# A change to a kernel

A Trainium2 kernel in Tile for eight cores. Each change is traced through the code before it is run; then its result is given, and at the end why.

## The inputs

From the reference program:

~~~python
kernel_name = 'mk_sandwich_d1_jaxref_r8_f4ca7e'
~~~

The reference program's inputs, by name, type and shape, before any split over the cores:

~~~text
L0_attn_x: bfloat16 [8, 512, 128]
L0_attn_w_q: bfloat16 [16, 64, 128]
L0_attn_w_k: bfloat16 [16, 64, 128]
L0_attn_w_v: bfloat16 [16, 64, 128]
L0_attn_w_o: bfloat16 [1024, 128]
L0_ffn_wqkv: bfloat16 [2, 128, 1536]
L0_ffn_q_scale: bfloat16 [2, 64]
L0_ffn_k_scale: bfloat16 [2, 64]
L0_ffn_wo: bfloat16 [2, 512, 128]
L0_ffn_ln_g: bfloat16 [2, 128]
L0_ffn_ln_b: bfloat16 [2, 128]
L0_ffn_w1: bfloat16 [2, 128, 682]
L0_ffn_b1: bfloat16 [2, 682]
L0_ffn_w2: bfloat16 [2, 341, 128]
L0_ffn_b2: bfloat16 [2, 128]
~~~

## The kernel

This version passes the check below.

~~~python
import math
import numpy as np
import ml_dtypes
import concourse.bass as bass
from concourse import mybir
BF = mybir.dt.bfloat16
F32 = mybir.dt.float32
AF = mybir.ActivationFunctionType
OP = mybir.AluOpType
AX = mybir.AxisListType
T = 512
HID = 341
SET_E = "natural_log_exp_and_others"
SET_G = "gelu_and_others"
def input_shard_spec():
    return {"L0_attn_x": (("core_a", "core_b", "hbm"), None, None)}
def _const_mats():
    eye = np.eye(128, dtype=np.float64)
    cen = eye - 1.0 / 128
    cl = cen.copy()
    cl[64:] = 0
    cu = cen.copy()
    cu[:64] = 0
    ones = np.full((128, 128), 1.0 / 128)
    brow = np.zeros((128, 128))
    brow[0] = 1
    brow[32] = 1
    blk = np.zeros((128, 2))
    blk[:64, 0] = 1
    blk[64:, 1] = 1
    key = np.arange(128)[:, None]
    q = np.arange(64)[None, :]
    ok = (key - q >= 0) & (key - q <= 64)
    m = np.where(ok, 0.0, -1e30)
    m_first = np.where(ok & (key >= 64), 0.0, -1e30)
    std = np.concatenate([m, m] * 4, axis=1)
    first = np.concatenate([m_first, m] * 4, axis=1)
    el = eye.copy()
    el[64:] = 0
    eu = eye.copy()
    eu[:64] = 0
    a = np.concatenate([eye, cen, ones, blk], axis=1)
    b = np.concatenate([cl, cu, brow, std, first, el, eu], axis=1)
    return a.astype(ml_dtypes.bfloat16), b.astype(ml_dtypes.bfloat16)
def _rope_tables():
    dh = 64
    half = np.arange(0, dh, 2, dtype=np.float32)
    inv = (1.0 / 10000.0 ** (half / dh)).astype(np.float32)
    t = np.arange(T, dtype=np.float32)
    fr = t[:, None] * inv[None, :]
    fr = np.concatenate([fr, fr], axis=-1).astype(np.float64)
    base = ((half + 0.4 * dh) / (1.4 * dh)).astype(np.float64)
    power = (t.astype(np.float64) - T // 2) / 32.0
    sc = base[None, :] ** power[:, None]
    sc = np.concatenate([sc, sc], axis=-1)
    sgn = np.where(np.arange(dh) < 32, -1.0, 1.0)
    a = np.stack([np.cos(fr) * sc, np.cos(fr) / sc], axis=1)
    b = np.stack([np.sin(fr) * sc * sgn, np.sin(fr) / sc * sgn], axis=1)
    a = a.reshape(4, 128, 2, 64).transpose(1, 0, 2, 3).reshape(128, 512)
    b = b.reshape(4, 128, 2, 64).transpose(1, 0, 2, 3).reshape(128, 512)
    return np.concatenate([a, b], axis=1).astype(np.float32)
def kernel(tc, ins, outs):
    nc = tc.nc
    PS = bass.MemoryType.PSUM
    x = ins["L0_attn_x"]
    out = outs[0]
    ca, cb = _const_mats()
    ca_d = nc.inline_tensor(ca, name="const_a")
    cb_d = nc.inline_tensor(cb, name="const_b")
    rope_d = nc.inline_tensor(_rope_tables(), name="const_rope")
    nosync = mybir.DependencyInfo(mybir.DependencyClass.NoSync, mybir.DependencyReason.DATA)
    with (
        tc.tile_pool(name="cst", bufs=1) as cst,
        tc.tile_pool(name="wk", bufs=4) as wk,
        tc.tile_pool(name="pp", bufs=6) as pp,
        tc.tile_pool(name="psM", bufs=8, space=PS) as psM,
    ):
        phase = {"load": None, "insts": []}
        def new_phase(table):
            ld = nc.scalar.preload_act_table_set(table)
            for i in phase["insts"]:
                tc.add_manual_dep(ld.ins, i.ins.name, nosync, reason="table order")
            phase["load"], phase["insts"] = ld, [ld]
        def act(o, i, f, **kw):
            r = nc.scalar.activation(o, i, f, **kw)
            if phase["load"] is not None:
                tc.add_manual_dep(r.ins, phase["load"].ins.name, nosync, reason="table order")
            phase["insts"].append(r)
            return r
        def M(name="psm"):
            return psM.tile([128, 512], F32, name=name, tag="M")
        xT = cst.tile([128, T], BF, name="xT")
        wT = [cst.tile([128, 1024], BF, name=f"w{i}T") for i in range(3)]
        cat = cst.tile([128, ca_d.shape[1]], BF, name="cat")
        cbt = cst.tile([128, cb_d.shape[1]], BF, name="cbt")
        rope = cst.tile([128, 2, 4, 2, 64], F32, name="rope")
        nc.scalar.dma_start(out=cat[:], in_=ca_d[:, :])
        nc.sync.dma_start_transpose(out=xT[:].unsqueeze(1), in_=x[0])
        for wt, nm in zip(wT, ("L0_attn_w_q", "L0_attn_w_k", "L0_attn_w_v")):
            nc.sync.dma_start_transpose(out=wt[:].unsqueeze(1), in_=ins[nm][:, :, :].flatten_outer_dims())
        new_phase(SET_E)
        eye = cat[:, 0:128]
        cen = cat[:, 128:256]
        ones = cat[:, 256:384]
        blk = cat[:, 384:386]
        cen_l = cbt[:, 0:128]
        cen_u = cbt[:, 128:256]
        brow = cbt[:, 256:384]
        m_std = cbt[:, 384:896]
        m_first = cbt[:, 896:1408]
        eye_l = cbt[:, 1408:1536]
        eye_u = cbt[:, 1536:1664]
        wqkv = cst.tile([128, 2, 1536], BF, name="wqkv")
        qk_s = cst.tile([128, 2, 2, 64], BF, name="qk_s")
        wo1 = cst.tile([128, 8, 128], BF, name="wo1")
        wo = cst.tile([128, 2, 4, 128], BF, name="wo")
        w1 = cst.tile([128, 2, 2 * HID], BF, name="w1")
        w2 = cst.tile([128, 2, 3, 128], BF, name="w2")
        b1r = cst.tile([1, 2, 2 * HID], BF, name="b1r")
        vecs = cst.tile([128, 3, 2], BF, name="vecs")
        w1g = cst.tile([128, 2, 6, 128], BF, name="w1g")
        b1z = cst.tile([128, 2, 6, 128], BF, name="b1z")
        V1 = cst.tile([128, 4, 16, 65], BF, name="V1")
        VO = cst.tile([128, 2, 4, 8, 65], BF, name="VO")
        VE = cst.tile([128, 2, 4, 8, 65], BF, name="VE")
        QK = cst.tile([128, 2, 8, 64 + T], BF, name="QK")
        OTL = cst.tile([128, 2, 4, T], BF, name="OTL")
        UT = cst.tile([128, 2, 3, T], BF, name="UT")
        XS = [cst.tile([128, T + 1], BF, name=f"XS{i}") for i in range(4)]
        eps = cst.tile([128, 1], F32, name="eps")
        lnb = cst.tile([128, 1], F32, name="lnb")
        nc.vector.memset(eps[:], 1e-5)
        mhalf = cst.tile([128, 2], F32, name="mhalf")
        nc.vector.memset(mhalf[:], -0.5)
        nc.vector.memset(lnb[:], 0.5 * 17 * math.log(2.0))
        nc.gpsimd.memset(V1[:, :, :, 64:65], 1.0)
        nc.gpsimd.memset(w2[64:128, :, 2], 0.0)
        for t_ in XS:
            nc.gpsimd.memset(t_[:], 0.0)
        nc.vector.memset(b1z[:], 0.0)
        nc.vector.memset(w1g[:, :, 2:6:3, 85:128], 0.0)
        sp = nc.sync.dma_start
        sp(out=wo1[:], in_=ins["L0_attn_w_o"][:, :].rearrange("(k p) d -> p k d", p=128))
        sp(out=wqkv[:, 0], in_=ins["L0_ffn_wqkv"][0])
        sp(out=cbt[:], in_=cb_d[:, :])
        sp(out=rope[:].rearrange("p a b c d -> p (a b c d)"), in_=rope_d[:, :])
        for i, nm in enumerate(("L0_ffn_q_scale", "L0_ffn_k_scale")):
            sp(out=qk_s[:, :, i, :], in_=ins[nm][:, :].partition_broadcast(128))
        with nc.allow_non_contiguous_dma(reason="small vectors"):
            sp(out=wo[:], in_=ins["L0_ffn_wo"][:, :, :].rearrange("l (k p) d -> p l k d", p=128))
            for i, nm in enumerate(("L0_ffn_ln_g", "L0_ffn_ln_b", "L0_ffn_b2")):
                sp(out=vecs[:, i, :], in_=ins[nm][:, :].rearrange("l p -> p l"), allow_slow_non_contiguous=True)
            sp(out=w1[:], in_=ins["L0_ffn_w1"][:, :, :].rearrange("l c n -> c l n"))
            sp(out=b1r[:], in_=ins["L0_ffn_b1"][:, :].unsqueeze(0))
            for l in range(2):
                sp(out=w2[:, l, 0:2], in_=ins["L0_ffn_w2"][l][0:256].rearrange("(k p) d -> p k d", p=128))
            sp(out=w2[:85, :, 2], in_=ins["L0_ffn_w2"][:, 256:341].rearrange("l p d -> p l d"))
            sp(out=wqkv[:, 1], in_=ins["L0_ffn_wqkv"][1])
        def ln_rs(dps, n):
            sq = wk.tile([128, 256], BF, name="lnsq")
            nc.scalar.activation(sq[:, :n], dps, AF.Square)
            vps = M("varps")
            nc.tensor.matmul(vps[:, :n], lhsT=ones, rhs=sq[:, :n], start=True, stop=True)
            rs = wk.tile([128, 256], F32, name="lnrs")
            act(rs[:, :n], vps[:, :n], AF.Ln, bias=eps[:])
            act(rs[:, :n], rs[:, :n], AF.Exp, scale=-0.5)
            return rs
        xn = cst.tile([128, T], BF, name="xn")
        QT = cst.tile([128, 8, T], BF, name="QT")
        KT = cst.tile([128, 8, T], BF, name="KT")
        OT = cst.tile([128, 8, T], BF, name="OT")
        RL = cst.tile([128, 16 + 16, 4], F32, name="RL")
        x1 = cst.tile([128, T], BF, name="x1")
        x1n = cst.tile([128, 4, 128], BF, name="x1n")
        vecf = cst.tile([128, 3, 2], F32, name="vecf")
        wo1c = cst.tile([128, 8, 128], BF, name="wo1c")
        wsum = cst.tile([128, 8], F32, name="wsum")
        tabA = cst.tile([128, 2, 4, 2, 64], BF, name="tabA")
        tabB = cst.tile([128, 2, 4, 2, 64], BF, name="tabB")
        w2c = cst.tile([128, 3, 128], BF, name="w2c")
        w2s = cst.tile([128, 3], F32, name="w2s")
        mine = cst.tile([128, 4, 128], BF, name="mine")
        every = [cst.tile([128, 8, 256], BF, name=f"every{h}") for h in range(2)]
        st = {"proj": [0, 0], "att": [0] * 4, "step": [0] * 4, "prep": 0}
        def project(h):
            c0 = 256 * h
            cs = slice(c0, c0 + 256)
            dps = M("xps")
            nc.tensor.matmul(dps[:, :256], lhsT=cen, rhs=xT[:, cs], start=True, stop=True)
            rs = ln_rs(dps[:, :256], 256)
            nc.vector.tensor_tensor(xn[:, cs], dps[:, :256], rs[:, :256], OP.mult)
            yield
            k = h
            for qd in range(4):
                for dst, w in ((QT, wT[0]), (KT, wT[1])):
                    ps = M("qkps")
                    p3 = ps[:].rearrange("p (a t) -> p a t", a=2)
                    for i in range(2):
                        p = 2 * qd + i
                        nc.tensor.matmul(p3[:, i, :], lhsT=w[:, p * 128:(p + 1) * 128], rhs=xn[:, cs], start=True, stop=True)
                    k += 1
                    if k % 2 == 0 and h == 0:
                        nc.scalar.activation(dst[:, 2 * qd:2 * qd + 2, cs], p3, AF.Copy)
                    else:
                        nc.vector.tensor_copy(dst[:, 2 * qd:2 * qd + 2, cs], p3)
                if qd % 2 == 0:
                    i = qd // 2
                    for c in (2 * h, 2 * h + 1):
                        ps = M("vps")
                        nc.tensor.matmul(ps[:], lhsT=xn[:, c * 128:(c + 1) * 128], rhs=wT[2][:, i * 512:(i + 1) * 512], start=True, stop=True)
                        src = ps[:].rearrange("p (b d) -> p b d", d=64)
                        if c == 0:
                            nc.scalar.activation(V1[:, c, 8 * i:8 * i + 8, 0:64], src, AF.Copy)
                        else:
                            nc.vector.tensor_copy(V1[:, c, 8 * i:8 * i + 8, 0:64], src)
                st["proj"][h] = qd + 1
                yield
        def norm_O(O, idx, on):
            o3 = O[:, 0:260].rearrange("p (b d) -> p b d", d=65)
            rl = RL[:, idx, :]
            nc.vector.reciprocal(rl.unsqueeze(2), o3[:, :, 64:65])
            nc.vector.tensor_tensor(
                on.rearrange("p (b d) -> p b d", d=64), o3[:, :, 0:64],
                rl.unsqueeze(2).to_broadcast([128, 4, 64]), OP.mult,
            )
        def transposed(on, n):
            tp = psM.tile([128, n, 128], BF, name="otps", tag="M")
            for i in range(n):
                nc.tensor.transpose(tp[:, i, :], on[:, i * 128:(i + 1) * 128], eye)
            return tp
        quads = [(c, qd) for c in range(4) for qd in range(4)]
        def attn_lane():
            while quads:
                c, qd = quads.pop(0)
                while st["proj"][0] <= qd or (c >= 2 and st["proj"][1] <= qd):
                    yield
                cs = slice(c * 128, (c + 1) * 128)
                blocks = list(range(c, -1, -1))
                groups = [blocks[i:i + 2] for i in range(0, len(blocks), 2)]
                Ps = []
                for g in groups:
                    S = [M("Se"), M("So")]
                    n = len(g)
                    for bi, kb in enumerate(g):
                        for j in range(2):
                            for par in range(2):
                                r0 = par * 64
                                nc.tensor.matmul(
                                    S[par][:, (bi * 2 + j) * 128:(bi * 2 + j + 1) * 128],
                                    lhsT=KT[r0:r0 + 64, 2 * qd + j, kb * 128:(kb + 1) * 128],
                                    rhs=QT[r0:r0 + 64, 2 * qd + j, cs],
                                    start=True, stop=True,
                                )
                    P = pp.tile([128, 2, 2, 2, 128], BF, name="P")
                    for par in range(2):
                        act(P[:, par, 0:n].rearrange("p b j q -> p (b j q)"), S[par][:, 0:n * 256], AF.Exp, scale=0.125)
                        if g[0] == c:
                            pv = P[:, par, 0]
                            nc.gpsimd.affine_select(pv, pv, pattern=[[0, 2], [1, 128]], compare_op=OP.is_ge, fill=0.0, base=0, channel_multiplier=-1)
                    Ps.append((g, P))
                    yield
                O = M("O")
                order = [(kb, bi, P) for g, P in Ps for bi, kb in enumerate(g)]
                order = order[1:] + order[:1]
                for ki, (kb, bi, P) in enumerate(order):
                    for j in range(2):
                        for par in range(2):
                            hl = 2 * j + par
                            nc.tensor.matmul(
                                O[:, hl * 65:hl * 65 + 65],
                                lhsT=P[:, par, bi, j, :],
                                rhs=V1[:, kb, 4 * qd + hl, :],
                                start=(ki == 0 and hl == 0), stop=(ki == len(order) - 1),
                                skip_group_check=True,
                            )
                on = wk.tile([128, 256], BF, name="on")
                norm_O(O, 4 * c + qd, on[:])
                yield
                tp = transposed(on, 2)
                nc.vector.tensor_copy(OT[:, 2 * qd:2 * qd + 2, cs], tp[:])
                st["att"][c] += 1
                yield
        def prep_tab(l):
            nc.gpsimd.tensor_tensor(tabA[:, l], rope[:, 0], qk_s[:, l].unsqueeze(1).to_broadcast([128, 4, 2, 64]), OP.mult)
            for hf in range(2):
                o = 32 * hf
                s2 = qk_s[:, l, :, 32 - o:64 - o].unsqueeze(1).to_broadcast([128, 4, 2, 32])
                nc.gpsimd.tensor_tensor(tabB[:, l, :, :, o:o + 32], rope[:, 1, :, :, o:o + 32], s2, OP.mult)
        def prep_ffn(l):
            if l == 0:
                nc.vector.tensor_copy(vecf[:], vecs[:])
            for ag in range(2):
                dst = w1g[:, l, 3 * ag:3 * ag + 3].rearrange("p a b -> p (a b)")[:, 0:HID]
                nc.gpsimd.tensor_scalar(dst, w1[:, l, ag * HID:(ag + 1) * HID], vecf[:, 0, l:l + 1], None, OP.mult)
                bps = M("b1ps")
                nc.tensor.matmul(bps[0:1, 0:HID], lhsT=vecs[:, 1, l:l + 1], rhs=w1[:, l, ag * HID:(ag + 1) * HID], start=True, stop=True)
                full = wk.tile([1, HID], F32, name="b1full")
                nc.vector.tensor_tensor(full[:], bps[0:1, 0:HID], b1r[:, l, ag * HID:(ag + 1) * HID], OP.add)
                bz = b1z[:, l, 3 * ag:3 * ag + 3].rearrange("p a b -> p (a b)")
                nc.vector.tensor_copy(bz[0:1, 0:HID], full[:])
                nc.vector.tensor_tensor(bz[32:33, 0:HID], full[:], bz[0:1, 0:HID], OP.subtract)
                yield
        def prep():
            while st["proj"][1] < 1:
                yield
            nc.gpsimd.memset(VO[:, :, :, :, 64:65], 1.0)
            nc.gpsimd.memset(VE[0:64, :, 0], 0.0)
            nc.gpsimd.memset(QK[:, :, :, 0:64], 0.0)
            nc.vector.tensor_reduce(wsum[:], wo1[:], AX.X, OP.add)
            nc.vector.tensor_scalar(wsum[:], wsum[:], 1.0 / 128, None, OP.mult)
            yield
            nc.gpsimd.tensor_tensor(wo1c[:], wo1[:], wsum[:].unsqueeze(2).to_broadcast([128, 8, 128]), OP.subtract)
            prep_tab(0)
            while st["att"][2] < 2:
                yield
            yield from prep_ffn(0)
            st["prep"] = 1
            yield from prep_ffn(1)
            prep_tab(1)
            st["prep"] = 2
            nc.vector.tensor_reduce(w2s[:], w2[:, 1], AX.X, OP.add)
            nc.vector.tensor_scalar(w2s[:], w2s[:], 1.0 / 128, None, OP.mult)
            yield
            nc.gpsimd.tensor_tensor(w2c[:], w2[:, 1], w2s[:].unsqueeze(2).to_broadcast([128, 3, 128]), OP.subtract)
            yield
            for u in range(4):
                while st["step"][u] < 4:
                    yield
                x1p = psM.tile([128, 128], BF, name="x1p", tag="M")
                h, j = divmod(u, 2)
                while st["step"][2 * h + 1] < 4:
                    yield
                nc.tensor.transpose(x1p[:], x1[:, 256 * h + j:256 * h + 256:2], eye)
                nc.vector.tensor_copy(x1n[:, u], x1p[:])
                yield
        def skew(dst, u, f):
            for hp in range(2):
                r = slice(64 * hp, 64 * hp + 64)
                f(dst[r, u * 128 + hp:u * 128 + hp + 128], r)
        def resid1(u):
            cs = slice(u * 128, (u + 1) * 128)
            n = 128
            ap = M("aps")
            for p in range(8):
                nc.tensor.matmul(ap[:, :n], lhsT=wo1c[:, p, :], rhs=OT[:, p, cs], start=(p == 0), stop=(p == 7))
            rs = ln_rs(ap[:, :n], n)
            t1 = wk.tile([128, 128], BF, name="t1")
            nc.vector.tensor_tensor(t1[:], ap[:, :n], rs[:, :n], OP.mult)
            nc.vector.tensor_tensor(x1[:, cs], t1[:], xT[:, cs], OP.add)
            yield
            dps = M("dps")
            nc.tensor.matmul(dps[:, :n], lhsT=cen, rhs=x1[:, cs], start=True, stop=True)
            rs = ln_rs(dps[:, :n], n)
            skew(XS[0], u, lambda o, r: nc.vector.tensor_tensor(o, dps[r, :n], rs[r, :n], OP.mult))
            yield
        def local_attn(l, u, X, XA):
            c0 = u * 128
            cs = slice(c0, c0 + 128)
            SQ = wk.tile([128, 8, 128], BF, name="SQ")
            for i in range(2):
                sqp = M("sqp")
                for b in range(4):
                    col = i * 512 + b * 128
                    nc.tensor.matmul(sqp[:, b * 128:(b + 1) * 128], lhsT=wqkv[:, l, col:col + 128], rhs=X[:, cs], start=True, stop=True)
                nc.scalar.activation(SQ[:, 4 * i:4 * i + 4].rearrange("p a t -> p (a t)"), sqp[:], AF.Square)
            yield
            vp = M("vp")
            nc.tensor.matmul(vp[:], lhsT=X[:, cs], rhs=wqkv[:, l, 1024:1536], start=True, stop=True)
            ssp = M("ssp")
            for b in range(8):
                nc.tensor.matmul(ssp[:, 2 * b:2 * b + 2], lhsT=SQ[:, b, :], rhs=blk, start=True, stop=True)
            rn = wk.tile([128, 16], F32, name="rn")
            nc.vector.tensor_scalar(rn[:], ssp[:, 0:16], 1e-24, None, OP.max)
            act(rn[:], rn[:], AF.Ln, scale=float(2 ** 17))
            act(rn[:], rn[:], AF.Exp, scale=-0.5, bias=lnb[:])
            nc.scalar.activation(VO[:, l, u, :, 0:64], vp[:].rearrange("p (h d) -> p h d", d=64), AF.Copy)
            nc.sync.dma_start(out=VE[64:128, l, u], in_=VO[0:64, l, u])
            if u < 3:
                nc.sync.dma_start(out=VE[0:64, l, u + 1], in_=VO[64:128, l, u])
            yield
            ms = []
            for i in range(2):
                qp = M("qp")
                nc.tensor.matmul(qp[:], lhsT=X[:, cs], rhs=wqkv[:, l, i * 512:(i + 1) * 512], start=True, stop=True)
                qn = wk.tile([128, 8, 64], BF, name="qn")
                nc.vector.tensor_tensor(qn[:], qp[:].rearrange("p (a d) -> p a d", d=64), rn[:, 8 * i:8 * i + 8].unsqueeze(2).to_broadcast([128, 8, 64]), OP.mult)
                m1 = wk.tile([128, 8, 64], BF, name="m1")
                m2 = wk.tile([128, 8, 64], BF, name="m2")
                nc.vector.tensor_tensor(m1[:], qn[:], tabA[:, l, u, i].unsqueeze(1).to_broadcast([128, 8, 64]), OP.mult)
                for hf in range(2):
                    o = 32 * hf
                    nc.vector.tensor_tensor(m2[:, :, o:o + 32], qn[:, :, 32 - o:64 - o], tabB[:, l, u, i, o:o + 32].unsqueeze(1).to_broadcast([128, 8, 32]), OP.mult)
                ms.append((m1, m2))
                if i == 0:
                    yield
            yield
            for i in range(2):
                tp = M("tp")
                m1f = ms[i][0][:].rearrange("p h d -> p (h d)")
                m2f = ms[i][1][:].rearrange("p h d -> p (h d)")
                for b in range(4):
                    s = slice(b * 128, (b + 1) * 128)
                    nc.tensor.matmul(tp[:, s], lhsT=m1f[:, s], rhs=eye, start=True, stop=False)
                    nc.tensor.matmul(tp[:, s], lhsT=m2f[:, s], rhs=eye, start=False, stop=True)
                nc.scalar.activation(QK[:, l, 4 * i:4 * i + 4, 64 + c0:64 + c0 + 128], tp[:].rearrange("p (b t) -> p b t", b=4), AF.Copy)
            yield
            P = pp.tile([128, 2, 4, 2, 64], BF, name="PL", bufs=3)
            S = [M("Se"), M("So")]
            for par in range(2):
                nc.tensor.matmul(S[par][:], lhsT=eye, rhs=(m_first if u == 0 else m_std), start=True, stop=False, skip_group_check=True)
            for j in range(4):
                for w in range(2):
                    for par in range(2):
                        r0 = par * 64
                        q0 = c0 + w * 64
                        nc.tensor.matmul(
                            S[par][:, (j * 2 + w) * 64:(j * 2 + w + 1) * 64],
                            lhsT=QK[r0:r0 + 64, l, 4 + j, q0:q0 + 128],
                            rhs=QK[r0:r0 + 64, l, j, 64 + q0:128 + q0],
                            start=False, stop=True, skip_group_check=True,
                        )
            for par in range(2):
                act(P[:, par].rearrange("p j w q -> p (j w q)"), S[par][:], AF.Exp, scale=8.0)
            yield
            on = wk.tile([128, 512], BF, name="onl")
            for hh in range(2):
                O = M("OL")
                for w in (1, 0):
                    for j in range(2):
                        for par in range(2):
                            hl = 2 * j + par
                            nc.tensor.matmul(
                                O[w * 64:(w + 1) * 64, hl * 65:hl * 65 + 65],
                                lhsT=P[:, par, 2 * hh + j, w, :],
                                rhs=(VO if w else VE)[:, l, u, 4 * hh + hl, :],
                                start=(hl == 0), stop=True, skip_group_check=True,
                            )
                norm_O(O, 16 + 8 * l + 2 * u + hh, on[:, hh * 256:(hh + 1) * 256])
            yield
            t4 = transposed(on, 4)
            nc.vector.tensor_copy(OTL[:, l, :, cs], t4[:])
            yield
            yp = M("yp")
            n = 128
            nc.tensor.matmul(yp[:, :n], lhsT=eye_l, rhs=X[:, cs], start=True, stop=False)
            nc.tensor.matmul(yp[:, :n], lhsT=eye_u, rhs=X[:, c0 + 1:c0 + 129], start=False, stop=False)
            for p in range(4):
                nc.tensor.matmul(yp[:, :n], lhsT=wo[:, l, p, :], rhs=OTL[:, l, p, cs], start=False, stop=(p == 3))
            skew(XA, u, lambda o, r: nc.vector.tensor_copy(o, yp[r, :n]))
            yield
        def ffn_norm(l, u, XA, hn):
            cs = slice(u * 128, (u + 1) * 128)
            dps = M("fps")
            nc.tensor.matmul(dps[:, :128], lhsT=cen, rhs=XA[:, cs], start=True, stop=True)
            rs = ln_rs(dps[:, :128], 128)
            nc.vector.tensor_tensor(hn[:], dps[:, :128], rs[:, :128], OP.mult)
        def ffn_gate(l, u, hn):
            ps = []
            for ag in (1, 0):
                p = M("gp")
                for ci in range(3):
                    s = slice(ci * 128, (ci + 1) * 128)
                    nc.tensor.matmul(p[:, s], lhsT=b1z[:, l, 3 * ag + ci], rhs=brow, start=True, stop=False)
                    nc.tensor.matmul(p[:, s], lhsT=w1g[:, l, 3 * ag + ci], rhs=hn[:], start=False, stop=True)
                ps.append(p)
            g = wk.tile([128, 384], BF, name="g")
            act(g[:], ps[0][:, 0:384], AF.Gelu)
            nc.vector.tensor_tensor(UT[:, l, :, u * 128:(u + 1) * 128], ps[1][:, 0:384].rearrange("p (a t) -> p a t", a=3), g[:].rearrange("p (a t) -> p a t", a=3), OP.mult)
        def ffn_out(u, XA, XN):
            c0, n = u * 128, 128
            cs = slice(c0, c0 + 128)
            yp = M("y2")
            nc.tensor.matmul(yp[:, :n], lhsT=eye_l, rhs=XA[:, cs], start=True, stop=False)
            nc.tensor.matmul(yp[:, :n], lhsT=eye_u, rhs=XA[:, c0 + 1:c0 + 129], start=False, stop=False)
            for ci in range(3):
                nc.tensor.matmul(yp[:, :n], lhsT=w2[:, 0, ci, :], rhs=UT[:, 0, ci, cs], start=False, stop=(ci == 2))
            skew(XN, u, lambda o, r: nc.vector.tensor_scalar(o, yp[r, :n], vecf[r, 2, 0:1], None, OP.add))
        XB = cst.tile([128, T + 1], BF, name="XB")
        nc.gpsimd.memset(XB[:], 0.0)
        hns = {}
        def gates(l, h):
            new_phase(SET_G)
            for u in (2 * h, 2 * h + 1):
                ffn_gate(l, u, hns[l, u])
            if (l, h) != (1, 1):
                new_phase(SET_E)
        def final(h):
            fp = M("fp")
            b0 = 256 * h
            var = wk.tile([128, 2], F32, name="fvar")
            for j in range(2):
                s = slice(j * 128, (j + 1) * 128)
                nc.tensor.matmul(fp[:, s], lhsT=XB[:, b0 + j:b0 + 256:2], rhs=cen_l, start=True, stop=False)
                nc.tensor.matmul(fp[:, s], lhsT=XB[:, b0 + 1 + j:b0 + 257:2], rhs=cen_u, start=False, stop=False)
                for ci in range(3):
                    nc.tensor.matmul(fp[:, s], lhsT=UT[:, 1, ci, b0 + j:b0 + 256:2], rhs=w2c[:, ci, :], start=False, stop=(ci == 2))
                scr = wk.tile([128, 128], BF, name="scr")
                nc.scalar.activation(scr[:], fp[:, s], AF.Square, accum_out=var[:, j:j + 1])
            nc.gpsimd.tensor_scalar(var[:], var[:], 1.0 / 128, 1e-5, OP.mult, OP.add)
            nc.gpsimd.tensor_tensor(var[:], var[:], mhalf[:], OP.pow)
            for j in range(2):
                s = slice(j * 128, (j + 1) * 128)
                nc.vector.scalar_tensor_tensor(mine[:, 2 * h + j, :], fp[:, s], var[:, j:j + 1], x1n[:, 2 * h + j, :], OP.mult, OP.add)
        def tile_lane(u):
            while st["att"][u] < 4:
                yield
            yield from resid1(u)
            for l in range(2):
                X, XA = XS[2 * l], XS[2 * l + 1]
                yield from local_attn(l, u, X, XA)
                while st["prep"] < l + 1:
                    yield
                hn = wk.tile([128, 128], BF, name="hn", bufs=8)
                hns[l, u] = hn
                ffn_norm(l, u, XA, hn)
                if l == 1:
                    skew(XB, u, lambda o, r: nc.gpsimd.tensor_scalar(o, XA[r, u * 128 + r.start // 64:u * 128 + r.start // 64 + 128], vecf[r, 2, 1:2], None, OP.add))
                ready.add((l, u))
                yield
                while (l, u // 2) not in gated:
                    yield True
                if l == 0:
                    ffn_out(u, XA, XS[2])
                yield
        ready, gated = set(), set()
        def gate_lane():
            for l, h in ((0, 0), (0, 1), (1, 0), (1, 1)):
                while not {(l, 2 * h), (l, 2 * h + 1)} <= ready:
                    yield
                gates(l, h)
                gated.add((l, h))
                yield
        def run(lanes):
            live = list(lanes)
            rounds = 0
            while live:
                rounds += 1
                assert rounds < 2000, st
                for g in list(live):
                    try:
                        next(g)
                    except StopIteration:
                        live.remove(g)
        def counted(u):
            g = tile_lane(u)
            while True:
                if u and st["step"][u - 1] <= st["step"][u]:
                    yield
                    continue
                before = st["att"][u]
                try:
                    r = next(g)
                except StopIteration:
                    st["step"][u] = 10 ** 6
                    return
                if before == 4 and not r:
                    st["step"][u] += 1
                yield
        run([project(0), attn_lane(), attn_lane(), project(1), counted(0), counted(1), counted(2), counted(3), gate_lane(), prep()])
        with tc.collective(replica_groups=[list(range(8))], shared_outs=[e[:] for e in every], sems=2) as cc:
            for h in range(2):
                final(h)
                cc.remote_dma_broadcast_einops(every[h][:], mine[:, 2 * h:2 * h + 2].rearrange("p j d -> p (j d)"), remote_sem=cc.sems[h], repeat="R p f -> S p R f")
                cc.wait_inc(cc.sems[h], 16, acquire=[every[h][:]])
                nc.sync.dma_start(out=out[:, 256 * h:256 * h + 256, :].rearrange("r (p j) d -> p r (j d)", j=2), in_=every[h][:])
~~~

## The check

Each version is built for the chip and then run in the instruction-level simulator with its race detector on. The run must end, and the outputs must be finite and agree with the reference within bounds. A version can fail by a data race, a semaphore race, a deadlock, NaN or inf, wrong values, a read of memory that it has not written, or a refusal by the build. The simulator fills memory that was never written with NaN and refuses most reads of bytes that still belong to an earlier tile. Tile gives a tile its slot at its first write; tiles of one tag take their slots in the order in which the code first writes them, while other ready work may be reordered; a deadlock over slots is found when the kernel is built.

## Change 1, to the kernel above

~~~diff
--- before.py
+++ after.py
@@ -39,7 +39,8 @@
     el[64:] = 0
     eu = eye.copy()
     eu[:64] = 0
-    a = np.concatenate([eye, cen, ones, blk], axis=1)
+    caus = np.where(np.arange(128)[None, :] >= np.arange(128)[:, None], 0.0, -1e30)
+    a = np.concatenate([eye, cen, ones, blk, caus, caus], axis=1)
     b = np.concatenate([cl, cu, brow, std, first, el, eu], axis=1)
     return a.astype(ml_dtypes.bfloat16), b.astype(ml_dtypes.bfloat16)
 def _rope_tables():
@@ -103,6 +104,7 @@
         cen = cat[:, 128:256]
         ones = cat[:, 256:384]
         blk = cat[:, 384:386]
+        caus = cat[:, 386:642]
         cen_l = cbt[:, 0:128]
         cen_u = cbt[:, 128:256]
         brow = cbt[:, 256:384]
@@ -183,6 +185,8 @@
         every = [cst.tile([128, 8, 256], BF, name=f"every{h}") for h in range(2)]
         st = {"proj": [0, 0], "att": [0] * 4, "step": [0] * 4, "prep": 0}
         def project(h):
+            while h and st["proj"][0] < 2:
+                yield
             c0 = 256 * h
             cs = slice(c0, c0 + 256)
             dps = M("xps")
@@ -199,7 +203,7 @@
                         p = 2 * qd + i
                         nc.tensor.matmul(p3[:, i, :], lhsT=w[:, p * 128:(p + 1) * 128], rhs=xn[:, cs], start=True, stop=True)
                     k += 1
-                    if k % 2 == 0 and h == 0:
+                    if k % 2 == 0:
                         nc.scalar.activation(dst[:, 2 * qd:2 * qd + 2, cs], p3, AF.Copy)
                     else:
                         nc.vector.tensor_copy(dst[:, 2 * qd:2 * qd + 2, cs], p3)
@@ -209,7 +213,7 @@
                         ps = M("vps")
                         nc.tensor.matmul(ps[:], lhsT=xn[:, c * 128:(c + 1) * 128], rhs=wT[2][:, i * 512:(i + 1) * 512], start=True, stop=True)
                         src = ps[:].rearrange("p (b d) -> p b d", d=64)
-                        if c == 0:
+                        if c % 2 == 0:
                             nc.scalar.activation(V1[:, c, 8 * i:8 * i + 8, 0:64], src, AF.Copy)
                         else:
                             nc.vector.tensor_copy(V1[:, c, 8 * i:8 * i + 8, 0:64], src)
@@ -241,6 +245,9 @@
                 for g in groups:
                     S = [M("Se"), M("So")]
                     n = len(g)
+                    if g[0] == c:
+                        for par in range(2):
+                            nc.tensor.matmul(S[par][:, 0:256], lhsT=eye, rhs=caus, start=True, stop=False, skip_group_check=True)
                     for bi, kb in enumerate(g):
                         for j in range(2):
                             for par in range(2):
@@ -249,14 +256,12 @@
                                     S[par][:, (bi * 2 + j) * 128:(bi * 2 + j + 1) * 128],
                                     lhsT=KT[r0:r0 + 64, 2 * qd + j, kb * 128:(kb + 1) * 128],
                                     rhs=QT[r0:r0 + 64, 2 * qd + j, cs],
-                                    start=True, stop=True,
+                                    start=(g[0] != c and bi == 0 and j == 0), stop=True,
+                                    skip_group_check=True,
                                 )
                     P = pp.tile([128, 2, 2, 2, 128], BF, name="P")
                     for par in range(2):
                         act(P[:, par, 0:n].rearrange("p b j q -> p (b j q)"), S[par][:, 0:n * 256], AF.Exp, scale=0.125)
-                        if g[0] == c:
-                            pv = P[:, par, 0]
-                            nc.gpsimd.affine_select(pv, pv, pattern=[[0, 2], [1, 128]], compare_op=OP.is_ge, fill=0.0, base=0, channel_multiplier=-1)
                     Ps.append((g, P))
                     yield
                 O = M("O")
@@ -301,7 +306,7 @@
                 nc.vector.tensor_tensor(bz[32:33, 0:HID], full[:], bz[0:1, 0:HID], OP.subtract)
                 yield
         def prep():
-            while st["proj"][1] < 1:
+            while st["proj"][1] < 2:
                 yield
             nc.gpsimd.memset(VO[:, :, :, :, 64:65], 1.0)
             nc.gpsimd.memset(VE[0:64, :, 0], 0.0)
@@ -311,6 +316,7 @@
             yield
             nc.gpsimd.tensor_tensor(wo1c[:], wo1[:], wsum[:].unsqueeze(2).to_broadcast([128, 8, 128]), OP.subtract)
             prep_tab(0)
+            st["prep0"] = 1
             while st["att"][2] < 2:
                 yield
             yield from prep_ffn(0)
@@ -502,7 +508,7 @@
                 s = slice(j * 128, (j + 1) * 128)
                 nc.vector.scalar_tensor_tensor(mine[:, 2 * h + j, :], fp[:, s], var[:, j:j + 1], x1n[:, 2 * h + j, :], OP.mult, OP.add)
         def tile_lane(u):
-            while st["att"][u] < 4:
+            while st["att"][u] < 4 or "prep0" not in st:
                 yield
             yield from resid1(u)
             for l in range(2):
@@ -556,7 +562,7 @@
                 if before == 4 and not r:
                     st["step"][u] += 1
                 yield
-        run([project(0), attn_lane(), attn_lane(), project(1), counted(0), counted(1), counted(2), counted(3), gate_lane(), prep()])
+        run([project(0), attn_lane(), attn_lane(), attn_lane(), project(1), counted(0), counted(1), counted(2), counted(3), gate_lane(), prep()])
         with tc.collective(replica_groups=[list(range(8))], shared_outs=[e[:] for e in every], sems=2) as cc:
             for h in range(2):
                 final(h)
~~~

### Trace

1. Hunks in order.
 - `_const_mats`: a [128,128] `caus` of 0 and -1e30, appended twice to `a`, which grows from 386 to 642 columns.
 - View `caus = cat[:, 386:642]`.
 - `project(1)` stalls until `proj[0]` is 2.
 - The copies of QT/KT and of V1 for h=1 are split between ACT and DVE.
 - `attn_lane`: a mask matmul into `S[par][:, 0:256]`, new start flags, and the GpSimd `affine_select` on P removed.
 - `prep` starts at `proj[1]` of 2 and sets `prep0`; `tile_lane` waits for it.
 - A third `attn_lane` (tags M, P, on).

2. Who writes `caus`? `cat` is `[128, ca_d.shape[1]]`, so it becomes [128,642], and the single DMA `cat[:] <- ca_d[:, :]` fills all of it. The columns are eye 0:128, cen to 256, ones to 384, blk to 386, and two copies of caus to 642. The slice matches to the column.

3. Is the mask oriented properly? S is `lhsT=KT`, `rhs=QT`, so its partition is the key and its column the query. `caus` has row = key, column = query, and is 0 where query >= key. `eye.T @ caus` gives it back. The removed select kept q - p >= 0, the same triangle, over the same two j blocks of `P[:, par, 0]`. Products of 0 and -1e30 are zero, -1e30 is finite in bf16, and the exponential of -1.25e29 is 0; `local_attn` already sends masks of -1e30 through Exp with scale 8. No NaN comes from here.

4. Accumulation flags, diagonal group, c=3, g=[3,2]. The mask matmul has start=True, so the bits of the whole bank clear and those of columns 0:256 are set on all four quadrants. bi=0, j=0,1 with start=False add onto 0:128 and 128:256. bi=1 writes 256:384 and 384:512, where the bits are clear, so it overwrites. The Trainium skill's page on PSUM states exactly this add-or-overwrite rule.
 For g=[1,0] of c=3, start is True only at bi=0, j=0, for each par, and S[0] and S[1] are separate tiles and so separate banks. Columns 128:512 then find clear bits and overwrite. For c=0, n=1, columns 0:256 are masked, added and read; nothing else is read.

5. Could a start=True matmul be moved behind its followers? All of these are TensorE writes to one tile. The mask overlaps the bi=0 writes directly. For disjoint columns, dependencies are kept by bank, and the same skill page says matmuls start and complete in program order.

6. Two row tiles in one bank? par 0 (rows 0:64) writes only S[0], par 1 only S[1]. The mask uses all 128 rows, so it shares rows with either half and cannot run beside it as a separate row tile. Exp on ACT reads after the matmuls by tile dependency. Removing the select removes only a GpSimd read-modify-write of P; PV now waits for Exp directly. Closed.

7. Space. The new cat adds 512 B per partition. cst comes to 147,006 B: among it wT 6,144, QK 18,432, QT/KT/OT 24,576, V1/VO/VE 24,960, every 8,192. wk: 10,908 x 4 + 2,048 = 45,680. pp: 2,048 x 6 + 2,048 x 3 = 18,432. The sum is 211,118 B against about 208 KiB. Padding each tile to 32 B adds about 500 B, which leaves near 1.2 KB. Tight, but under.

8. Rounds, to test the gates. R2 `proj[0]`=1; R3 2, and project(1) starts; R4 `proj[1]`=1; R5 `proj[0]`=4 and `proj[1]`=2, so prep writes its memsets and wsum; R6 prep writes wo1c, tabA/tabB for l=0 and sets `prep0`. Quads (0,0), (0,1), (0,2) finish in R4, R5, R6, and (0,3) in R7, so `att[0]`=4 at R7.
 Question: does a stall on `prep0` raise `step` falsely, since `counted` adds one whenever `before == 4 and not r`? `prep0` is set in R6, before R7, so the stall is never taken with att at 4. wo1c is written before `resid1` reads it, and the VO/VE/QK memsets precede `local_attn` at R9.

9. Later rounds. `att[1]`=4 at R11, `att[2]`=2 at R14 (prep_ffn(0) then runs; `prep`=1 at R16), `att[2]`=4 at R17, `att[3]`=4 at R22. Lane 0 needs `prep` at R18, and it is there. prep reads x1 for u=0 near R20, when step[1] is about 10, and for u=2 when step[3] reaches 4 at R25, so x1 is written first. Lane u-1 always precedes lane u, so VE and QK neighbours are written first.

10. Slots with three attention lanes. No M tile is carried over a yield, since S, O and otps are read before each one. P is carried: two groups at most per lane, so 3 x 2 = 6 = bufs. A P lives two rounds, too short for six newer ones to be written before its PV. `on` lives one round: 3 of 4.

11. Do tile lanes bunch up? Gate (0,0) fires at R22, so lanes 0 and 1 run l=1 together, and lane 3 (started R22) joins them: q steps at R26 and R27, tp at R28. Then m1 wants 6 live tiles with 4 slots. Order: c0, c1, c3, c0 fit; the fifth (c1) waits for lane 0's tp matmuls. Those need lane 0's m1 and m2, already in slots, and an M slot; the qp tiles ahead drain through qn (3 of 4). Nothing in lane 0's tp depends on the fifth m1, so ready work releases it: a stall, no cycle. PL at R29: three of three. SQ, rn, onl: three of four.

12. Does the table order close a cycle? The gates fall at R22, R33 and later, and each load depends only on acts written earlier, outside the R26 to R28 crowding.

13. Moved copies: ACT and DVE both may read PSUM and write bf16 SBUF; tile dependencies order them before the QT, KT and V1 reads. AF.Copy is a filler in every table set.

14. Weighing: the riskiest new access is the start=False score matmul on the masked bank; it closes with `rhs=caus, start=True`, which clears the whole bank first. The residual risks are the thin SBUF margin and the m1 crowding, neither shown to fail. A pass is forecast.

Verdict before the run: it passes the check (chance of passing: 85 in 100).

### Result

The version passed the check.

## Why change 1 passed

A near version read memory that it had not written, or went out of bounds:

~~~text
concourse.bass_interp.WorkerFailure: Worker process crashed during simulation: 1 (exit code 1), 2 (exit code 1), 3 (exit code 1), 4 (exit code 1), 5 (exit code 1), 6 (exit code 1), 7 (exit code 1), 8 (exit code 1)
Worker 1 raised RuntimeError: Attempt to read data for sbuf tensor wo1c_177 (id: 44) accessed memory that's uninitialized
(The other workers' errors are in this exception's `raised`, and on stderr.)
~~~

From that version to this one:

~~~diff
--- before.py
+++ after.py
@@ -307,5 +307,5 @@
                 yield
         def prep():
-            while st["proj"][1] < 4:
+            while st["proj"][1] < 2:
                 yield
             nc.gpsimd.memset(VO[:, :, :, :, 64:65], 1.0)
@@ -317,4 +317,5 @@
             nc.gpsimd.tensor_tensor(wo1c[:], wo1[:], wsum[:].unsqueeze(2).to_broadcast([128, 8, 128]), OP.subtract)
             prep_tab(0)
+            st["prep0"] = 1
             while st["att"][2] < 2:
                 yield
@@ -508,5 +509,5 @@
                 nc.vector.scalar_tensor_tensor(mine[:, 2 * h + j, :], fp[:, s], var[:, j:j + 1], x1n[:, 2 * h + j, :], OP.mult, OP.add)
         def tile_lane(u):
-            while st["att"][u] < 4:
+            while st["att"][u] < 4 or "prep0" not in st:
                 yield
             yield from resid1(u)
~~~

The place most at risk is the first read of `wo1c`. The generators run in rounds, so code order decides whether its write precedes that read; this rule comes from the code.

`project(1)` starts in round 3, once `proj[0]` is 2, and reaches 2 in round 5. `prep` leaves `while st["proj"][1] < 2:` that round, yields after `wsum`, and in round 6 writes `wo1c` and sets `st["prep0"] = 1`. With three attention lanes `att[0]` becomes 4 in round 7, and `counted(0)` then issues `lhsT=wo1c[:, p, :]`. The write is one round earlier, and `"prep0" not in st` holds `tile_lane` in any other schedule.

The near version waits for `proj[1]` of 4, reached in round 7, and `prep` comes last in `run`, so it writes `wo1c` in round 8, after `resid1(0)` in round 7. Nothing had written the tile, which is the message: `wo1c_177`, "memory that's uninitialized". The message names the tile but not the reader; `resid1` is its only reader in the code.

In the kernel before the change, `project(1)` was not delayed, so `wo1c` was written in round 3, against a first read in round 8.

The mask holds too: `rhs=caus, start=True` clears the bank's written bits, not its data, and overwrites columns 0:256; the start=False scores then add there and overwrite where the bits are clear, by the rule on the Trainium skill's PSUM page.

On a chip. No chip run of this version is shown, and a pass in the simulator leaves that open.

The trace in hindsight. The forecast was right, and step 8 decided it: `proj[1]`=2 in round 5, `wo1c` and `prep0` in round 6, `att[0]`=4 in round 7. The recount gives the same rounds, and also 147,006, 45,680, 18,432 and 211,118 B in step 7. 

The run settles step 7's thin margin (about 1,700 B before padding) and step 11's six m1 tiles on four slots: the build accepted both. Step 11 rested partly on how ready work is reordered. Step 8 shows the `prep0` stall is never taken while `att[0]` is 4, so here the earlier `prep` threshold alone already orders the write.

To carry over. When a change delays one Python generator or speeds up another, recount the rounds for every tile that one lane writes and another reads, here `wo1c`, and check that the write is issued first or that a flag like `prep0` holds the reader.
